# A change to a kernel

A Trainium2 kernel in Tile for eight cores. Each change is traced through the code before it is run; then its result is given, and at the end why.

## The inputs

From the reference program:

~~~python
kernel_name = 'mk_perceiver_d1_seqx_r2_2c8477'
~~~

The reference program's inputs, by name, type and shape, before any split over the cores:

~~~text
x: bfloat16 [1, 512, 512]
ctx_1024: bfloat16 [1, 8192, 512]
L0_xattn_w_sim: bfloat16 [1536]
L0_xattn_b_sim: bfloat16 [1]
L0_xattn_W_qv: bfloat16 [2048, 512]
L0_xattn_b_qv: bfloat16 [512]
L0_attn_Wq: bfloat16 [512, 1024]
L0_attn_bq: bfloat16 [1024]
L0_attn_Wk: bfloat16 [512, 256]
L0_attn_bk: bfloat16 [256]
L0_attn_Wv: bfloat16 [512, 256]
L0_attn_bv: bfloat16 [256]
L0_attn_Wo: bfloat16 [1024, 512]
L0_attn_bo: bfloat16 [512]
L0_ffn_gate_w: bfloat16 [512, 8]
L0_ffn_sh_gate: bfloat16 [512, 1024]
L0_ffn_sh_up: bfloat16 [512, 1024]
L0_ffn_sh_down: bfloat16 [1024, 512]
L0_ffn_rt_gate: bfloat16 [8, 512, 1024]
L0_ffn_rt_up: bfloat16 [8, 512, 1024]
L0_ffn_rt_down: bfloat16 [8, 1024, 512]
~~~

## The kernel

This version passes the check below. Parts that the changes do not touch are left out, as marked.

~~~python
import numpy as np
import concourse.bass as bass
from concourse import mybir
from contextlib import ExitStack
AX = ("core_a", "core_b", "hbm")
GROUPS = [list(range(8))]
BF = mybir.dt.bfloat16
F32 = mybir.dt.float32
I32 = mybir.dt.int32
ACTF = mybir.ActivationFunctionType
ALU = mybir.AluOpType
AXX = mybir.AxisListType.X
CAP = 128
WARM0 = 8
def input_shard_spec():
    return {
        "ctx_1024": (None, AX, None),
        "L0_ffn_rt_gate": (AX, None, None),
        "L0_ffn_rt_up": (AX, None, None),
        "L0_ffn_rt_down": (AX, None, None),
    }
def _consts():
    p = np.arange(128)
    ident = np.eye(128, dtype=np.float32)
    e16 = (p[:, None] % 16 == np.arange(16)[None, :]).astype(np.float32)
    ustrict = (p[:, None] < p[None, :]).astype(np.float32)
    iota = np.broadcast_to(p[None, :].astype(np.float32), (128, 128)).copy()
    expand = np.zeros((128, 128), np.float32)
    for q in range(16):
        expand[q, q::16] = 1.0
    rot = np.zeros((128, 128), np.float32)
    for m in range(128):
        if m % 64 < 32:
            rot[m + 32, m] = -1.0
        else:
            rot[m - 32, m] = 1.0
    d = 64
# ... lines 38 to 40 left out
    for s in range(8):
        pos = np.array([c * 128 + s * 16 + q for c in range(4) for q in range(16)], np.float32)
        ang = (pos[:, None] * inv[None, :]).astype(np.float32)
        cs = np.concatenate([np.cos(ang), np.cos(ang)], -1).T
        sn = np.concatenate([np.sin(ang), np.sin(ang)], -1).T
# ... lines 46 to 52 left out
def kernel(tc, ins, outs):
# ... lines 54 to 59 left out
    c_f32 = nc.inline_tensor(np.concatenate([ident_n, e16_n], axis=1).astype(np.float32), name="c_f32")
    eid_n = np.broadcast_to(np.arange(8, dtype=np.float32)[:, None, None], (8, 128, 1))
    c_rope = nc.inline_tensor(np.concatenate([rope_n.reshape(8, 128, 256), eid_n], axis=2).copy(), name="c_rope")
    c_mask = nc.inline_tensor(mask_n.astype(b16), name="c_mask")
    pid = nc.sync.partition_id()
# ... lines 65 to 68 left out
    V, A, G = nc.vector, nc.scalar, nc.gpsimd
    st = ExitStack()
    ET = mybir.EngineType
    with st, tc.manual_schedule(engines={ET.PE, ET.Activation, ET.DVE, ET.SP}):
# ... lines 73 to 79 left out
        def S(name):
            return ps_s.tile([128, 512], F32, name=name, tag="s")
        def T(name, dt=BF):
            return ps_t.tile([128, 1024 if dt == BF else 512], dt, name=name, tag="t")
        def O(name):
            return ps_o.tile([128, 512], F32, name=name, tag="o")
        dma = nc.sync.dma_start
        xt = [p1.tile([128, 512], BF, name=f"xt{c}") for c in range(4)]
        ct = [p1.tile([128, 2, 512], BF, name=f"ct{j}") for j in range(4)]
        cv = ctx.rearrange("(p j) d -> p j d", j=8)
        identt = sb.tile([128, 128], BF, name="identt")
        w12 = sb.tile([12, 128], BF, name="w12")
        dma(out=xt[0][:], in_=x[0:128, :])
        dma(out=xt[1][:], in_=x[128:256, :])
        dma(out=identt[:], in_=c_id[:, :])
        dma(out=w12[:], in_=wsim.rearrange("(k p) -> k p", p=128))
# ... lines 96 to 100 left out
        wqv = p1.tile([128, 17, 512], BF, name="wqv")
        wv_v = ins["L0_xattn_W_qv"][:, :].rearrange("(c p) n -> p c n", p=128)
        G.memset(wqv[:, 16, :], 0.0)
        xo = sb.tile([64, 512], BF, name="xo")
        w1b = p1.tile([128, 512], BF, name="w1b")
        cf = sb.tile([128, 144], F32, name="cf")
        cbf = sb.tile([128, 528], BF, name="cbf")
        dma(out=wqv[:, 4:8, :], in_=wv_v[:, 4:8, :])
        for c in range(4):
            dma(out=xo[16 * c : 16 * c + 16, :], in_=x[bass.ds(pid * 16 + c * 128, 16), :])
        dma(out=wqv[:, 8:12, :], in_=wv_v[:, 8:12, :])
        dma(out=w1b[:], in_=wsim[0:512].partition_broadcast(128))
        dma(out=cf[:], in_=c_f32[:, :])
        dma(out=cbf[:], in_=c_bf[:, :])
        dma(out=wqv[:, 0:4, :], in_=wv_v[:, 0:4, :])
        dma(out=wqv[0:1, 16, :], in_=ins["L0_xattn_b_qv"][None, :])
        dma(out=wqv[:, 12:16, :], in_=wv_v[:, 12:16, :])
        wkk = sb.tile([128, 5, 256], BF, name="wkk")
        wvv = sb.tile([128, 5, 256], BF, name="wvv")
        wq = sb.tile([128, 5, 1024], BF, name="wq")
        wkr = sb.tile([128, 5, 256], BF, name="wkr")
        wqp = sb.tile([128, 5, 1024], BF, name="wqp")
        for t_, nm, bn in ((wkk, "L0_attn_Wk", "L0_attn_bk"), (wvv, "L0_attn_Wv", "L0_attn_bv")):
            G.memset(t_[:, 4, :], 0.0)
            dma(out=t_[:, 0:4, :], in_=ins[nm][:, :].rearrange("(c p) n -> p c n", p=128))
            dma(out=t_[0:1, 4, :], in_=ins[bn][None, :])
        rope = sb.tile([128, 257], F32, name="rope")
        dma(out=rope[:], in_=c_rope[bass.ds(pid, 1), :, :].rearrange("a p f -> (a p) f"))
        ropv = rope[:, 0:256].rearrange("p (k s t) -> p k s t", k=2, s=2)
        eid = rope[:, 256:257]
        mrow = sb.tile([128, 128], BF, name="mrow")
        dma(out=mrow[:], in_=c_mask[bass.ds(pid, 1), :, :].rearrange("a p f -> (a p) f"))
        gwb = sb.tile([128, 4, 8], BF, name="gwb")
        dma(out=gwb[:], in_=ins["L0_ffn_gate_w"][:, :].rearrange("(c p) n -> p c n", p=128), allow_slow_non_contiguous=True)
        G.memset(wq[:, 4, :], 0.0)
        dma(out=wq[:, 0:4, :], in_=ins["L0_attn_Wq"][:, :].rearrange("(c p) n -> p c n", p=128))
        dma(out=wq[0:1, 4, :], in_=ins["L0_attn_bq"][None, :])
        wo = sb.tile([128, 9, 512], BF, name="wo")
        G.memset(wo[:, 8, :], 0.0)
        shg = sb.tile([128, 4, 1024], BF, name="shg")
        shu = sb.tile([128, 4, 1024], BF, name="shu")
        shd = sb.tile([128, 8, 512], BF, name="shd")
        rtg = sb.tile([128, 4, 1024], BF, name="rtg")
        rtu = sb.tile([128, 4, 1024], BF, name="rtu")
        rtd = sb.tile([128, 8, 512], BF, name="rtd")
        def load_o():
            wo_v = ins["L0_attn_Wo"][:, :].rearrange("(b h g d) n -> h d b g n", b=2, h=2, g=4)
            for hh in range(2):
                for b in range(2):
                    dma(out=wo[64 * hh : 64 * hh + 64, 4 * b : 4 * b + 4, :], in_=wo_v[hh, :, b])
            dma(out=wo[0:1, 8, :], in_=ins["L0_attn_bo"][None, :])
        def load_m(t_, src):
            v = src.rearrange("(c p) n -> p c n", p=128)
            st_ = t_.shape[1] // 4
            for j in range(0, t_.shape[1], st_):
                dma(out=t_[:, j : j + st_], in_=v[:, j : j + st_])
# ... lines 157 to 165 left out
        ones = sb.tile([128, 128], BF, name="ones")
        V.memset(ones[:], 1.0)
        wrm = sb.tile([128, 512], BF, name="wrm")
        V.memset(wrm[:], 0.0)
        def warm(n, pool=None):
            w_ = T("warmt", F32) if pool == "t" else S("warm")
            for _ in range(n):
                mm(w_[:, 0:512], lhsT=wrm[:, 0:128], rhs=wrm[:], start=True, stop=True)
        warm(WARM0)
        onesd = sb.tile([128, 128], BF, name="onesd")
        V.memset(onesd[:], 1.0 / 512.0)
        onesf = sb.tile([128, 128], F32, name="onesf")
        V.memset(onesf[:], 1.0)
        epst = sb.tile([128, 1], F32, name="epst")
        V.memset(epst[:], 1e-5)
        wf = sb.tile([128, 3, 4], F32, name="wf")
        w2f, w3f = wf[:, 1, :], wf[:, 2, :]
        gwf = sb.tile([128, 4, 8], F32, name="gwf")
        G.tensor_copy(gwf[:], gwb[:])
        e64 = sb.tile([128, 4, 64], BF, name="e64")
# ... lines 186 to 188 left out
        def rstd(out, var, P):
            A.activation(out, var, ACTF.Ln, bias=epst[0:P, :])
            A.activation(out, out, ACTF.Exp, scale=-0.5)
        def ln_stat(src, P, name):
            b6 = wk.tile([P, 6], F32, name=name + "_b6", tag="b6")
            mv = sb.tile([P, 2], F32, name=name + "_mv")
            rs = sb.tile([P, 1], F32, name=name + "_rs")
            V.bn_stats(b6[:], src)
            V.bn_aggr(mv[:], b6[:])
            return mv, rs
        def ln_rs(st_, P=128):
            rstd(st_[1][:], st_[0][:, 1:2], P)
        def ln_norm(dst, src, st_):
            V.tensor_scalar(dst, src, st_[0][:, 0:1], st_[1][:, 0:1], op0=ALU.subtract, op1=ALU.mult)
        hc = [p1.tile([128, 512], BF, name=f"hc{c}") for c in range(4)]
        gT = [p1.tile([128, 4, 256], BF, name=f"gT{h}") for h in range(2)]
        cT = [p1.tile([128, 4, 512], BF, name=f"cT{h}") for h in range(2)]
        def ctx_transpose(j2, pool, engs):
            dst = cT[j2 // 2][:, :, (j2 % 2) * 256 : (j2 % 2) * 256 + 256]
            for q_ in range(2):
                t = pool[0].tile([128, 1024], BF, name="ctp", tag=pool[1])
                for d_ in range(2):
                    for jj in range(2):
                        nc.tensor.transpose(t[:, (d_ * 2 + jj) * 128 : (d_ * 2 + jj + 1) * 128], ct[j2][:, jj, (2 * q_ + d_) * 128 : (2 * q_ + d_) * 128 + 128], ident)
                engs[q_](dst[:, 2 * q_ : 2 * q_ + 2], t[:, 0:512].rearrange("p (d k) -> p d k", d=2))
        def hc_transpose(h):
            for q_ in range(2):
                t = (ps_o if h else ps_s).tile([128, 1024], BF, name="htp", tag="o" if h else "s")
# ... lines 217 to 220 left out
                for d_ in range(2):
                    dc = 2 * q_ + d_
                    if q_ == 0:
                        V.tensor_scalar(gT[h][:, dc, :], t[:, d_ * 256 : d_ * 256 + 256], w3f[:, dc : dc + 1], w2f[:, dc : dc + 1], op0=ALU.mult, op1=ALU.add)
                    else:
                        A.activation(gT[h][:, dc, :], t[:, d_ * 256 : d_ * 256 + 256], ACTF.Identity, scale=w3f[:, dc : dc + 1], bias=w2f[:, dc : dc + 1])
        nmh = sb.tile([128, 4, 2], F32, name="nmh")
        negm = sb.tile([128, 4], F32, name="negm")
        lsum = sb.tile([128, 4], F32, name="lsum")
        lsh = sb.tile([128, 4, 2], F32, name="lsh")
        sts, pts, pTs = {}, {}, {}
        def smax(c, h):
            V.tensor_reduce(nmh[:, c, h : h + 1], sts[c, h][:], axis=AXX, op=ALU.max, negate=True)
        def smm(c, h, red=True):
            s = sts[c, h] = O("s") if c == 2 else S("s")
            for dc in range(4):
                mm(s[:], lhsT=gT[c // 2][:, dc, (c % 2) * 128 : (c % 2) * 128 + 128], rhs=cT[h][:, dc, :], start=(dc == 0), stop=(dc == 3))
            if red:
                smax(c, h)
        def sexp(c):
            V.tensor_tensor(negm[:, c : c + 1], nmh[:, c, 0:1], nmh[:, c, 1:2], op=ALU.min)
            pts[c] = [wk.tile([128, 512], BF, name=f"pt{h}", tag=f"pt{h}") for h in range(2)]
            for h in range(2):
                A.activation(pts[c][h][:], sts[c, h][:], ACTF.Exp, bias=negm[:, c : c + 1], accum_out=lsh[:, c, h : h + 1])
        def ptrans(c):
            pTs[c] = []
            for h, eng in ((0, V.tensor_copy), (1, A.copy)):
                tp = T("ptp")
                for j in range(4):
                    nc.tensor.transpose(tp[:, j * 128 : j * 128 + 128], pts[c][h][:, j * 128 : j * 128 + 128], ident)
                pT = wk.tile([128, 4, 128], BF, name=f"pT{h}", tag=f"pT{h}", bufs=3)
                eng(pT[:].rearrange("p a b -> p (a b)"), tp[:, 0:512])
                pTs[c].append(pT)
        def pv(c, sl=slice(0, 512), pool=None):
            o = (pool or O)("o")
            for j in range(8):
                mm(o[:, 0 : sl.stop - sl.start], lhsT=pTs[c][j // 4][:, j % 4, :], rhs=ct[j // 2][:, j % 2, sl], start=(j == 0), stop=(j == 7))
            return o
        a1 = sb.tile([128, 4], F32, name="a1")
        def a1_dot(c):
            junk = wk.tile([128, 512], BF, name="junk", tag="junk")
            V.scalar_tensor_tensor(junk[:], hc[c][:], 1.0, w1b[:], op0=ALU.mult, op1=ALU.mult, accum_out=a1[:, c : c + 1])
        wqb = sb.tile([128, 12], BF, name="wqb")
        wob = sb.tile([128, 9], BF, name="wob")
        wqs = sb.tile([128, 12], F32, name="wqs")
        wos = sb.tile([128, 9], F32, name="wos")
        def fold_rows(w, n, name, after=None):
            f = p1.tile([128, n, 128], F32, name=name)
            if after is not None:
                G.tensor_copy(f[:, 0, 0:1], after)
            for j in range(0, n, 4):
                e = min(j + 4, n)
                G.tensor_tensor(f[:, j:e], w[:, j:e, 0:128], w[:, j:e, 128:256], op=ALU.add)
                for d in (256, 384):
                    G.tensor_tensor(f[:, j:e], f[:, j:e], w[:, j:e, d : d + 128], op=ALU.add)
            for d in (64, 32):
                G.tensor_tensor(f[:, :, 0:d], f[:, :, 0:d], f[:, :, d : 2 * d], op=ALU.add)
            return f
        def row_sum(w, k, dst):
            junk = wk.tile([128, 512], BF, name="junka", tag="junka")
            A.activation(junk[:], w[:, k, :], ACTF.Copy, accum_out=dst)
        def wo_sum(k):
            row_sum(wo, k, wos[:, k : k + 1])
        def reorder_q(b, h, eng):
            eng(
                wqp[:, :, b * 512 : b * 512 + 512].rearrange("p k (g h d) -> p k h g d", g=4, h=2)[:, :, h],
                wq[:, :, b * 512 + h * 256 : b * 512 + h * 256 + 256].rearrange("p k (g d) -> p k g d", g=4),
            )
        fq = fold_rows(wqv[:, 4:12, :], 8, "fq")
        pt_, po_, VC, AC = (ps_t, "t"), (ps_o, "o"), V.tensor_copy, A.copy
        s0 = ln_stat(xt[0][:], 128, "lx0")
        ln_rs(s0)
# ... lines 293 to 328 left out
        msend = sb.tile([128, 4], F32, name="msend")
        V.tensor_scalar_mul(msend[:], negm[:], -1.0)
        mall = sb.tile([128, 8, 4], F32, name="mall")
        with tc.collective(replica_groups=GROUPS, shared_outs=[mall[:]], sems=1) as cc:
            inc = cc.remote_dma_broadcast_einops(mall[:], msend[:], remote_sem=cc.sems[0], repeat="R p f -> S p R f")
            cc.wait_inc(cc.sems[0], inc, acquire=[mall[:]])
        a1_dot(0)
        a1_dot(1)
        V.tensor_copy(wo[0:1, 0, 0:1], mall[0:1, 0, 0:1])
        mg = sb.tile([128, 4], F32, name="mg")
        V.tensor_reduce(mg[:], mall[:].rearrange("p r c -> p c r"), axis=AXX, op=ALU.max)
        wgt = sb.tile([128, 4], F32, name="wgt")
# ... lines 341 to 343 left out
        dma(out=shg[:, 0:2], in_=shg_v[:, 0:2])
# ... lines 345 to 347 left out
        osA = p1.tile([128, 3, 516], BF, name="osA")
        osB = p1.tile([128, 1, 516], BF, name="osB")
        V.tensor_tensor(lsum[:], lsh[:, :, 0], lsh[:, :, 1], op=ALU.add)
        lw = sb.tile([128, 4], F32, name="lw")
        V.tensor_tensor(lw[:], lsum[:], wgt[:], op=ALU.mult)
        V.tensor_scalar_mul(osA[:, 0, 0:512], o0[:], wgt[:, 0:1])
        for os_, sl in ((osA, slice(0, 3)), (osB, slice(3, 4))):
            G.memset(os_[:, :, 514:516], 0.0)
            G.tensor_copy(os_[:, :, 512], lw[:, sl])
            G.tensor_tensor(os_[:, :, 513], lw[:, sl], os_[:, :, 512], op=ALU.subtract)
        so = ln_stat(xo[:], 64, "lo")
        for k in (13, 14, 15):
# ... lines 360 to 364 left out
        M = sb.tile([128, 4], F32, name="M")
        V.tensor_tensor(M[:], mg[:], a1[:], op=ALU.add)
        mx1 = sb.tile([128, 1], F32, name="mx1")
        V.tensor_reduce(mx1[:], M[:], axis=AXX, op=ALU.max)
        ln_rs(so, 64)
        V.tensor_reduce(wqs[:, 0:8], fq[:, :, 0:32], axis=AXX, op=ALU.add)
        A.activation(osA[:, 1, 0:512], o1[:], ACTF.Copy, scale=wgt[:, 1:2])
        for k in range(3):
# ... lines 373 to 375 left out
        V.tensor_scalar_mul(wqb[:], wqs[:], 1.0 / 512.0)
        o3a = pv(3, slice(0, 256))
        tm = T("mxT", F32)
        nc.tensor.transpose(tm[0:1, 0:128], mx1[:], identf)
        o3b = pv(3, slice(256, 384))
        o3c = pv(3, slice(384, 512), S)
        mxp = sb.tile([128, 1], F32, name="mxp")
        G.memset(mxp[:], 0.0)
        V.tensor_reduce(mxp[0:1, :], tm[0:1, 0:128], axis=AXX, op=ALU.max)
        hco = sb.tile([64, 512], BF, name="hco")
# ... lines 386 to 389 left out
        fT = sb.tile([128, 17, 64], BF, name="fT")
# ... lines 391 to 397 left out
        nmx = sb.tile([128, 1], F32, name="nmx")
        V.tensor_scalar_mul(nmx[:], t[:, 0:1], -1.0)
        eb = sb.tile([128, 4], BF, name="eb")
# ... lines 401 to 403 left out
        def mean1(ks, stop=False):
            for k in ks:
                mm(mps[:, 0:64], lhsT=wqb[:, k - 4 : k - 3].to_broadcast([128, 128]), rhs=fT[:, k, :], start=False, stop=(stop and k == ks[-1]), skip_group_check=True)
        for n in range(4):
            mm(x1h[n // 2][:, (n % 2) * 64 : (n % 2) * 64 + 64], lhsT=xo[:, n * 128 : n * 128 + 128], rhs=ident[0:64, 0:64], start=(n % 2 == 0), stop=False, skip_group_check=True)
        def x1_part(ks, last=False, ns=range(4)):
            for k in ks:
                for n in ns:
                    mm(x1h[n // 2][:, (n % 2) * 64 : (n % 2) * 64 + 64], lhsT=wqv[:, k, n * 128 : n * 128 + 128], rhs=fT[:, k, :], start=False, stop=(last and k == ks[-1]), skip_group_check=True)
        x1_part([16, 0])
        orA = p1.tile([128, 3, 516], BF, name="orA")
        orB = p1.tile([128, 1, 516], BF, name="orB")
        with tc.collective(replica_groups=GROUPS, shared_outs=[orA[:], orB[:]], sems=2) as cc:
            SZ = {"S": 8, "R": 8, "q": 16}
            incA = cc.remote_dma_broadcast_einops(orA[:], osA[:], remote_sem=cc.sems[0], rearrange="R (S q) c f -> S (R q) c f", sizes=SZ)
            incB = cc.remote_dma_broadcast_einops(orB[:], osB[:], remote_sem=cc.sems[1], rearrange="R (S q) c f -> S (R q) c f", sizes=SZ)
            cc.wait_inc(cc.sems[0], incA, acquire=[orA[:]])
            cc.wait_inc(cc.sems[1], incB, acquire=[orB[:]])
        hqp = [T("hq", F32), S("hq3")]
        rl = sb.tile([128, 64], F32, name="rl")
        def hq_mm(cs):
            for c in cs:
                or_ = orB[:, 0] if c == 3 else orA[:, c]
                hq = hqp[c // 3]
                for u_ in range(2):
                    mm(hq[:, 256 + 16 * c : 272 + 16 * c], lhsT=or_[:, 512 + u_ : 513 + u_].to_broadcast([128, 128]), rhs=e16, start=(u_ == 0), stop=(u_ == 1))
                for dc in range(4):
                    mm(hq[:, dc * 64 + c * 16 : dc * 64 + c * 16 + 16], lhsT=or_[:, dc * 128 : dc * 128 + 128], rhs=e16, start=True, stop=True)
        def hq_norm(n_, h):
            sl = slice(48, 64) if h else slice(0, 48)
            w_ = sl.stop - sl.start
            hqv = hqp[h][:, 0:256].rearrange("p (d t) -> p d t", d=4)
            if n_ == 0:
                V.reciprocal(rl[:, sl], hqp[h][:, 256 + sl.start : 256 + sl.stop])
            elif n_ == 1:
                V.tensor_tensor(fT[:, 4:8, sl], hqv[:, :, sl], rl[:, sl].unsqueeze(1).to_broadcast([128, 4, w_]), op=ALU.mult)
            else:
                V.tensor_tensor(fT[:, 8:12, sl], fT[:, 4:8, sl], fT[:, 0:4, sl], op=ALU.mult)
        hq_mm((0, 1, 2))
        hq_norm(0, 0)
# ... lines 444 to 449 left out
        re = sb.tile([128, 1], F32, name="re")
        V.reciprocal(re[:], t[:, 4:5])
        hq_mm((3,))
        x1_part([1, 2, 3])
        reorder_q(0, 0, A.copy)
        A.copy(shg[0:1, 2, 0:1], orB[0:1, 0, 0:1])
        for j in (2, 3):
            dma(out=shg[:, j], in_=shg_v[:, j])
        load_m(shu, ins["L0_ffn_sh_up"][:, :])
        shd_v = ins["L0_ffn_sh_down"][:, :].rearrange("(c p) n -> p c n", p=128)
        dma(out=shd[:, 0:2], in_=shd_v[:, 0:2])
        x1b = sb.tile([128, 256], BF, name="x1b")
        for h in range(2):
            A.copy(x1b[:, 128 * h : 128 * h + 128], x1h[h][:, 0:128])
        reorder_q(0, 1, A.copy)
        hq_norm(1, 0)
        hcbar = sb.tile([128, 4], F32, name="hcbar")
# ... lines 467 to 474 left out
        reorder_q(1, 1, V.tensor_copy)
        V.tensor_reduce(wos[:, 3:4], wo[:, 3, :], axis=AXX, op=ALU.add)
        x1_part(range(4, 8))
        for dc in range(4):
# ... lines 479 to 482 left out
        mean_s = sb.tile([128, 64], F32, name="mean_s")
        A.copy(mean_s[:], mps[:, 0:64])
        for k in (7, 8):
            wo_sum(k)
        d1b = sb.tile([128, 4, 64], BF, name="d1b")
        d1 = sb.tile([128, 4, 64], F32, name="d1")
        sq1 = sb.tile([128, 4, 64], BF, name="sq1")
        hs = [slice(0, 2), slice(2, 4)]
        def cen1(dst, h):
            V.tensor_tensor(dst[:, hs[h]], x1h[h][:, 0:128].rearrange("p (c t) -> p c t", c=2), mean_s[:].unsqueeze(1).to_broadcast([128, 2, 64]), op=ALU.subtract)
        for h in range(2):
            x1_part(range(10, 16), True, (2 * h, 2 * h + 1))
# ... lines 495 to 500 left out
        x1s = sb.tile([128, 256], F32, name="x1s")
        x1T = sb.tile([128, 5, 64], BF, name="x1T")
        G.memset(x1T[:, 4, :], 1.0)
        stdb = sb.tile([128, 64], BF, name="stdb")
        rs1 = sb.tile([128, 64], F32, name="rs1")
        ln1 = sb.tile([128, 64], F32, name="ln1")
# ... lines 507 to 510 left out
        KO = [4, 0, 1, 2, 3]
# ... lines 512 to 514 left out
        def xin(kc):
            return d1b[:, kc, :] if kc < 4 else stdb[:]
        def k_mm(r, kcs):
            w_ = (wkk, wkr)[r]
            for b in range(2):
                for kc in kcs:
                    mm(kps[r][:, b * 64 : b * 64 + 64], lhsT=w_[:, kc, b * 128 : b * 128 + 128], rhs=xin(kc), start=(kc == 0 and b == 0), stop=(kc == 4), skip_group_check=True)
        def q_mm(b, kcs):
            for g in range(4):
                for kc in kcs:
                    mm(qps_[b][:, g * 64 : g * 64 + 64], lhsT=wqp[:, kc, (b * 4 + g) * 128 : (b * 4 + g) * 128 + 128], rhs=xin(kc), start=(kc == 0 and g == 0), stop=(kc == 4), skip_group_check=True)
# ... lines 526 to 539 left out
        rr = sb.tile([128, 2, 2, 64], F32, name="rr")
        def rope_rs(k):
            V.tensor_tensor(rr[:, k], ropv[:, k], rs1[:].unsqueeze(1).to_broadcast([128, 2, 64]), op=ALU.mult)
        rope_rs(0)
        G.tensor_tensor(x1T[:, 0:4, :], d1[:], rs1[:].unsqueeze(1).to_broadcast([128, 4, 64]), op=ALU.mult)
        for h in range(2):
            A.copy(x1s[:, 128 * h : 128 * h + 128], x1h[h][:, 0:128])
        for k in range(4, 7):
            wo_sum(k)
        ksend = sb.tile([128, 2, 64], BF, name="ksend")
        vsend = sb.tile([64, 256], BF, name="vsend")
        k1_ = sb.tile([128, 2, 64], F32, name="k1_")
        k2_ = sb.tile([128, 2, 64], F32, name="k2_")
# ... lines 553 to 555 left out
        rope_rs(1)
        V.tensor_tensor(ksend[:], k1_[:], k2_[:], op=ALU.add)
        qb = sb.tile([128, 2, 4, 2, 4, 16], BF, name="qb")
        G.memset(qb[:], 0.0)
        qs = sb.tile([128, 2, 256], BF, name="qs")
        qc = sb.tile([128, 2, 256], BF, name="qc")
        vps = O("vps")
        def v_mm(ns):
            for n_ in ns:
                mm(vps[0:64, 0:256], lhsT=x1T[:, KO[n_], :], rhs=wvv[:, KO[n_], :], start=(n_ == 0), stop=(n_ == 4))
        for b in range(2):
            for dst, r in ((qc, 0), (qs, 1)):
                V.tensor_tensor(dst[:, b].rearrange("p (g t) -> p g t", g=4), qps_[b][:, 0:256].rearrange("p (g t) -> p g t", g=4), rr[:, 1, r, :].unsqueeze(1).to_broadcast([128, 4, 64]), op=ALU.mult)
            v_mm((3, 4) if b else (0, 1, 2))
            mm(qrp_[b][:, 0:256], lhsT=ident, rhs=qc[:, b, :], start=True, stop=False)
            mm(qrp_[b][:, 0:256], lhsT=rotm, rhs=qs[:, b, :], start=False, stop=True)
            for hh in range(2):
                sl = slice(64 * hh, 64 * hh + 64)
                A.copy(qb[sl, b, :, hh], qrp_[b][sl, 0:256].rearrange("p (g c q) -> p c g q", g=4, c=4))
        kall = sb.tile([128, 8, 128], BF, name="kall")
        vall = sb.tile([128, 4, 256], BF, name="vall")
        with tc.collective(replica_groups=GROUPS, shared_outs=[kall[:]], sems=1) as cc:
            inc = cc.remote_dma_broadcast_einops(kall[:], ksend[:].rearrange("p b t -> p (b t)"), remote_sem=cc.sems[0], repeat="R p f -> S p R f")
            cc.wait_inc(cc.sems[0], inc, acquire=[kall[:]])
        kview = kall[:].rearrange("p r (b c q) -> p b c r q", b=2, c=4)
        sat, pat, PTt = {}, {}, {}
        def at_a(c):
            n = (c + 1) * 128
            for b in range(2):
                s = sat[c, b] = S("sa")
                mm(s[:, c * 128 : n], lhsT=expd, rhs=mrow[:], start=True, stop=False, skip_group_check=True)
                mm(s[:, 0:n], lhsT=qb[:, b, c].rearrange("p h g q -> p (h g q)"), rhs=kview[:, b, 0 : c + 1], start=False, stop=True, skip_group_check=True)
        at_a(3)
        V.tensor_copy(vsend[:], vps[0:64, 0:256])
        V.tensor_copy(shd[0:1, 2, 0:1], vsend[0:1, 0:1])
        with tc.collective(replica_groups=GROUPS, shared_outs=[vall[:]], sems=1) as cc:
            inc = cc.remote_dma_broadcast_einops(vall[:], vsend[:], remote_sem=cc.sems[0], repeat="R (c q) f -> S (R q) c f", sizes={"R": 8, "q": 16, "c": 4})
            cc.wait_inc(cc.sems[0], inc, acquire=[vall[:]])
        for j in (2, 4, 6):
            dma(out=shd[:, j : j + 2], in_=shd_v[:, j : j + 2])
        load_m(rtg, ins["L0_ffn_rt_gate"][0])
        load_m(rtu, ins["L0_ffn_rt_up"][0])
        ot = sb.tile([128, 2, 4, 64], BF, name="ot")
# ... lines 599 to 601 left out
        la0 = [sb.tile([128, 2], F32, name=f"la0_{c}") for c in range(2)]
        nms = {}
        def at_m(c):
            n = (c + 1) * 128
            for b in range(2):
                nm = nms[c, b] = wk.tile([128, 1], F32, name="nm", tag="nm", bufs=8)
                V.tensor_reduce(nm[:], sat[c, b][:, 0:n], axis=AXX, op=ALU.max, negate=True)
        def at_b(c):
            n = (c + 1) * 128
            pat[c] = [wk.tile([128, 512], BF, name=f"p_{b}", tag=f"p_{b}", bufs=3) for b in range(2)]
            for b in range(2):
                acc = {"accum_out": la0[c][:, b : b + 1]} if c < 2 else {}
                A.activation(pat[c][b][:, 0:n], sat[c, b][:, 0:n], ACTF.Exp, bias=nms[c, b][:], **acc)
        def at_n(c):
            n = (c + 1) * 128
            for b in range(2):
                V.tensor_scalar_mul(pat[c][b][:, 0:n], pat[c][b][:, 0:n], la0[c][:, b : b + 1])
        def at_c(c):
            n = (c + 1) * 128
            PTt[c] = []
            for b in range(2):
                tp = T("ptt")
                PT = wk.tile([128, 4, 128], BF, name=f"PT{b}", tag=f"PT{b}", bufs=3)
                for k in range(c + 1):
                    nc.tensor.transpose(tp[:, k * 128 : k * 128 + 128], pat[c][b][:, k * 128 : k * 128 + 128], ident)
                src = tp[:, 0:n].rearrange("p (k q) -> p k q", q=128)
                if b == 0 or c in (0, 2):
                    V.tensor_copy(PT[:, 0 : c + 1, :], src)
                else:
                    A.copy(PT[:, 0 : c + 1, :], src)
                PTt[c].append(PT)
        def at_d(c, av, la, c0, w_):
            for b in range(2):
                for hh in range(2):
                    sl = slice(64 * hh, 64 * hh + 64)
                    for dst, is_l in ((la, True), (av, False)) if la is not None else ((av, False),):
                        dv = dst[sl, 0 : 8 * w_].rearrange("p (b g c q) -> p b c g q", b=2, g=4, q=16)[:, b, c - c0]
                        for k in range(c + 1):
                            rhs = PTt[c][b][:, k, hh * 64 : hh * 64 + 64].rearrange("p (g q) -> p g q", g=4)
                            lhsT = ones[:, 0:64] if is_l else vall[:, k, (2 * b + hh) * 64 : (2 * b + hh) * 64 + 64]
                            mm(dv, lhsT=lhsT, rhs=rhs, start=(k == 0), stop=(k == c), skip_group_check=True)
        rla = sb.tile([128, 256], F32, name="rla")
# ... lines 644 to 665 left out
        at_n(0)
        at_d(1, av1, None, 1, 16)
        A.activation(rla[:], lap[:, 0:256], ACTF.Ln)
        A.activation(rla[:], rla[:], ACTF.Exp, scale=-1.0)
        at_c(0)
        warm(1)
        at_d(0, av0, None, 0, 16)
        V.tensor_tensor(ott[:, :, 32:64], avp[:, 0:256].rearrange("p (bg t) -> p bg t", t=32), rla[:].rearrange("p (bg t) -> p bg t", t=32), op=ALU.mult)
        for c, av in ((1, av1), (0, av0)):
            A.copy(ott[:, :, 16 * c : 16 * c + 16], av[:, 0:128].rearrange("p (bg t) -> p bg t", t=16))
        G.tensor_scalar_mul(wob[:], wos[:], 1.0 / 512.0)
        x2p = [S("x2p0"), S("x2p1")]
        mps2 = O("mps2")
        first = True
        for k in range(9):
            rhs = ot[:, (k - 1) // 4, (k - 1) % 4, :] if k else ones[:, 0:64]
            mm(mps2[:, 0:64], lhsT=wob[:, (k + 8) % 9 : (k + 8) % 9 + 1].to_broadcast([128, 128]), rhs=rhs, start=(k == 0), stop=(k == 8))
        g1 = sb.tile([128, 4, 64], F32, name="g1")
        V.tensor_tensor(g1[:], d1[:], mps2[:, 0:64].unsqueeze(1).to_broadcast([128, 4, 64]), op=ALU.subtract)
        for h_ in range(2):
            for k in range(9):
                rhs = ot[:, (k - 1) // 4, (k - 1) % 4, :] if k else ones[:, 0:64]
                for n in range(2):
                    mm(x2p[h_][:, n * 64 : n * 64 + 64], lhsT=wo[:, (k + 8) % 9, (2 * h_ + n) * 128 : (2 * h_ + n) * 128 + 128], rhs=rhs, start=(k == 0 and n == 0), stop=(k == 8), skip_group_check=True)
        d2b = sb.tile([128, 4, 64], BF, name="d2b")
        d2 = sb.tile([128, 4, 64], F32, name="d2")
        sq2 = sb.tile([128, 4, 64], BF, name="sq2")
        x2v = [x2p[h_][:, 0:128].rearrange("p (c t) -> p c t", c=2) for h_ in range(2)]
        for h_ in range(2):
            V.tensor_tensor(d2b[:, hs[h_]], x2v[h_], g1[:, hs[h_]], op=ALU.add)
            V.tensor_tensor(d2[:, hs[h_]], x2v[h_], g1[:, hs[h_]], op=ALU.add)
            V.tensor_tensor(sq2[:, hs[h_]], d2b[:, hs[h_]], d2b[:, hs[h_]], op=ALU.mult)
        es1.close()
        p3 = st.enter_context(tc.sbuf_pool(name="p3", bufs=1, reuse_waits="tile"))
        xrow = [p3.tile([64, 256], BF, name=f"xrow{h_}") for h_ in range(2)]
        lg = S("lg")
        def lg_mm(dcs):
            for dc in dcs:
                mm(lg[0:64, 0:8], lhsT=d2[:, dc, :], rhs=gwf[:, dc, :], start=(dc == 0), stop=(dc == 3))
        for h_ in range(2):
            t = T("xnr")
            for dc in range(2):
                nc.tensor.transpose(t[0:64, dc * 128 : dc * 128 + 128], d2b[:, 2 * h_ + dc, :], ident)
            A.copy(xrow[h_][:], t[0:64, 0:256])
            if h_ == 0:
                lg_mm((0, 1))
# ... lines 712 to 714 left out
        def shared_in(ps_, w_, i0, i1):
            for i in range(i0, i1):
                for dc in range(4):
                    mm(ps_[:, i * 64 : i * 64 + 64], lhsT=w_[:, dc, i * 128 : i * 128 + 128], rhs=d2b[:, dc, :], start=(dc == 0), stop=(dc == 3))
        lnk = p3.tile([64, 1], F32, name="lnk")
        rsk = p3.tile([64, 1], F32, name="rsk")
        stdk = p3.tile([64, 1], F32, name="stdk")
        rs2 = p3.tile([128, 64], F32, name="rs2")
# ... lines 723 to 732 left out
        x2b = p3.tile([128, 256], BF, name="x2b")
        x2s = p3.tile([128, 256], F32, name="x2s")
        x2lo = p3.tile([128, 256], BF, name="x2lo")
        for h_ in range(2):
            V.tensor_tensor(x2s[:, 128 * h_ : 128 * h_ + 128], x2p[h_][:, 0:128], x1s[:, 128 * h_ : 128 * h_ + 128], op=ALU.add)
        lgs = p3.tile([64, 8], F32, name="lgs")
        V.tensor_copy(lgs[:], lg[0:64, 0:8])
        mx8 = p3.tile([64, 8], F32, name="mx8")
        V.max(mx8[:], lgs[:])
        ix8 = p3.tile([64, 8], mybir.dt.uint32, name="ix8")
        route = p3.tile([64, 4], BF, name="route")
        G.memset(route[:], 0.0)
        z = p3.tile([64, 3], F32, name="z")
        V.tensor_scalar_mul(z[:, 0:1], mx8[:, 0:1], -1.0)
        V.tensor_copy(x2b[:], x2s[:])
        A.activation(z[:, 1:2], z[:, 0:1], ACTF.Exp, scale=rsk[:, 0:1])
        A.activation(rs2[:], st2[:, 0:64], ACTF.Ln, bias=epst[:])
        A.activation(rs2[:], rs2[:], ACTF.Exp, scale=-0.5)
        A.preload_act_table_set("silu_and_others")
        V.max_index(ix8[:], mx8[:], lgs[:])
        V.tensor_copy(route[:, 0:1], ix8[:, 0:1])
        V.tensor_scalar(z[:, 2:3], z[:, 1:2], 1.0, stdk[:, 0:1], op0=ALU.add, op1=ALU.mult)
        with nc.allow_low_precision(reason="scores travel in bf16"):
            V.reciprocal(route[:, 1:2], z[:, 2:3])
        t1 = p3.tile([128, 512], F32, name="t1")
        sth = p3.tile([128, 512], F32, name="sth")
        rs2v = rs2[:].unsqueeze(1).to_broadcast([128, 8, 64])
        V.tensor_tensor(t1[:].rearrange("p (i t) -> p i t", i=8), sg[:].rearrange("p (i t) -> p i t", i=8), rs2v, op=ALU.mult)
        A.activation(sth[:], t1[:], ACTF.Silu)
        xall = [p3.tile([128, 4, 256], BF, name=f"xall{h_}") for h_ in range(2)]
        rall = p3.tile([128, 4, 4], BF, name="rall")
        with tc.collective(replica_groups=GROUPS, shared_outs=[xall[0][:], xall[1][:], rall[:]], sems=3) as cc:
            SZ3 = {"R": 8, "q": 16, "c": 4}
            incs = [cc.remote_dma_broadcast_einops(d_[:], s_[:], remote_sem=cc.sems[n], repeat="R (c q) f -> S (R q) c f", sizes=SZ3) for n, (d_, s_) in enumerate(((xall[0], xrow[0]), (xall[1], xrow[1]), (rall, route)))]
            G.tensor_tensor(x2lo[:], x2s[:], x2b[:], op=ALU.subtract)
            for n, d_ in enumerate((xall[0], xall[1], rall)):
                cc.wait_inc(cc.sems[n], incs[n], acquire=[d_[:]])
        def shared_down(a, b):
            for ih in range(a, b):
                i, h = ih // 2, ih % 2
                mm(fb[0:64, h * 256 : h * 256 + 256], lhsT=sact[:, i, :], rhs=shd[:, i, h * 256 : h * 256 + 256], start=False, stop=False, skip_group_check=True)
        sthr = p3.tile([128, 512], F32, name="sthr")
        for h_ in range(2):
            G.tensor_tensor(sthr[:, 256 * h_ : 256 * h_ + 256].rearrange("p (i t) -> p i t", i=4), sth[:, 256 * h_ : 256 * h_ + 256].rearrange("p (i t) -> p i t", i=4), rs2v[:, 0:4], op=ALU.mult)
        A.copy(rtd[0:1, 0, 0:1], rall[0:1, 0, 0:1])
        rtd_v = ins["L0_ffn_rt_down"][0].rearrange("(c p) n -> p c n", p=128)
        for h_ in range(2):
            dma(out=rtd[:, 4 * h_ : 4 * h_ + 4], in_=rtd_v[:, 4 * h_ : 4 * h_ + 4])
        msk = p3.tile([128, 4], BF, name="msk")
        V.tensor_scalar(msk[:], rall[:, :, 0], eid, None, op0=ALU.is_equal)
        scr = p3.tile([128, 4], F32, name="scr")
        V.tensor_tensor(scr[:], rall[:, :, 1], msk[:], op=ALU.mult)
        big = p3.tile([128, 4], F32, name="big")
        V.tensor_scalar(big[:], rall[:, :, 0], eid, 4096.0, op0=ALU.not_equal, op1=ALU.mult)
        sact = p3.tile([128, 8, 64], BF, name="sact")
        def sact_half(h):
            V.tensor_tensor(sact[:, 4 * h : 4 * h + 4].rearrange("p a b -> p (a b)"), sthr[:, 256 * h : 256 * h + 256], su[:, 256 * h : 256 * h + 256], op=ALU.mult)
        fb = S("fb")
        def xr_mm():
            for dc in range(4):
                for x_ in (x2b, x2lo):
                    mm(fb[0:64, dc * 128 : dc * 128 + 128], lhsT=x_[:, dc * 64 : dc * 64 + 64], rhs=ident, start=(dc == 0 and x_ is x2b), stop=False, skip_group_check=True)
        tpos = t = S("pos")
        mm(t[:, 0:4], lhsT=ustr, rhs=msk[:], start=True, stop=False, skip_group_check=True)
        mm(t[:, 1:4], lhsT=ones[:], rhs=msk[:, 0:3], start=False, stop=False, skip_group_check=True)
        mm(t[:, 2:4], lhsT=ones[:], rhs=msk[:, 0:2], start=False, stop=False, skip_group_check=True)
        mm(t[:, 3:4], lhsT=ones[:], rhs=msk[:, 0:1], start=False, stop=True, skip_group_check=True)
        xr_mm()
        cnti = p3.tile([1, 1], I32, name="cnti")
        oh8 = p3.tile([128, 4, 8], BF, name="oh8")
        V.tensor_tensor(oh8[:], iota[:, 0:8].unsqueeze(1).to_broadcast([128, 4, 8]), rall[:, :, 0:1].to_broadcast([128, 4, 8]), op=ALU.is_equal)
        tcnt = S("cnt")
        pos = p3.tile([128, 4], F32, name="pos")
        def dispatch(k, pool, mid, before_xs, after_xs):
            sel = pool.tile([128, 4, CAP], BF, name=f"sel{k}", tag=f"sel{min(k, 1)}")
            if k:
                pk = pool.tile([128, 4], F32, name=f"pk{k}", tag=f"pk{min(k, 1)}")
                V.tensor_scalar_add(pk[:], pos[:], -float(CAP) * k)
            else:
                pk = pos
            sels = pool.tile([128, 4, CAP], BF, name=f"sels{k}", tag=f"sels{min(k, 1)}")
            for c in range(4):
                V.tensor_scalar(sels[:, c, :], iota[:, 0:CAP], pk[:, c : c + 1] if k else tpos[:, c : c + 1], scr[:, c : c + 1], op0=ALU.is_equal, op1=ALU.mult)
            if k == 0:
                V.tensor_tensor(pos[:], tpos[:, 0:4], big[:], op=ALU.add)
            before_xs()
            xs = [T("xs", F32), T("xs", F32)]
            for n_, c in enumerate((0, 1, 2, 3)):
                for dc in range(4):
                    mm(xs[dc // 2][:, (dc % 2) * CAP : (dc % 2) * CAP + CAP], lhsT=xall[dc // 2][:, c, (dc % 2) * 128 : (dc % 2) * 128 + 128], rhs=sels[:, c, :], start=(n_ == 0 and dc % 2 == 0), stop=(n_ == 3), skip_group_check=True)
            xsT = [pool.tile([128, 2, CAP], BF, name=f"xsT{k}_{h}", tag=f"xsT{min(k, 1)}_{h}") for h in range(2)]
            V.tensor_copy(xsT[0][:].rearrange("p a b -> p (a b)"), xs[0][:, 0 : 2 * CAP])
            A.copy(xsT[1][:].rearrange("p a b -> p (a b)"), xs[1][:, 0 : 2 * CAP])
            after_xs()
            actT = [pool.tile([128, 2, CAP], BF, name=f"actT{k}_{i}", tag=f"actT{min(k, 1)}_{i}") for i in range(4)]
            yp = [O("yp"), T("yp", F32)]
            def down(i2):
                for i in range(2):
                    I = i2 * 2 + i
                    for h in range(2):
                        mm(yp[h][0:CAP, 0:256], lhsT=actT[i2][:, i, :], rhs=rtd[:, I, h * 256 : h * 256 + 256], start=(I == 0), stop=(I == 7))
            for i2 in range(4):
                g, u = S("g"), S("u")
                for t_, w_ in ((g, rtg), (u, rtu)):
                    for i in range(2):
                        for dc in range(4):
                            I = i2 * 2 + i
                            mm(t_[:, i * CAP : i * CAP + CAP], lhsT=w_[:, dc, I * 128 : I * 128 + 128], rhs=xsT[dc // 2][:, dc % 2, :], start=(dc == 0), stop=(dc == 3))
                gv, uv = g[:, 0 : 2 * CAP], u[:, 0 : 2 * CAP]
                th = pool.tile([128, 2 * CAP], F32, name=f"th{k}_{i2}", tag=f"th{min(k, 1)}_{i2}")
                A.activation(th[:], gv, ACTF.Silu)
                V.tensor_tensor(actT[i2][:].rearrange("p a b -> p (a b)"), th[:], uv, op=ALU.mult)
                if i2 == 1:
                    for c in range(4):
                        V.tensor_scalar(sel[:, c, :], iota[:, 0:CAP], pk[:, c : c + 1], None, op0=ALU.is_equal)
                if i2:
                    down(i2 - 1)
            stp = T("stp")
            for c in range(4):
                nc.tensor.transpose(stp[0:CAP, c * 128 : c * 128 + 128], sel[:, c, :], ident)
            selT = pool.tile([128, 4, 128], BF, name=f"selT{k}", tag=f"selT{min(k, 1)}")
            A.copy(selT[0:CAP].rearrange("p a b -> p (a b)"), stp[0:CAP, 0:512])
            mid()
            down(3)
            y = pool.tile([128, 512], BF, name=f"y{k}", tag=f"y{min(k, 1)}")
            V.tensor_copy(y[0:CAP, 0:256], yp[0][0:CAP, 0:256])
            A.copy(y[0:CAP, 256:512], yp[1][0:CAP, 0:256])
            return selT, y
        def before_xs():
            sact_half(0)
        def after_xs():
            for c in range(4):
                mm(tcnt[0:1, 0:8], lhsT=ones[:, 0:1], rhs=oh8[:, c, :], start=(c == 0), stop=(c == 3))
            shared_down(0, 3)
            sact_half(1)
            V.tensor_reduce(cnti[:], tcnt[0:1, 0:8], axis=AXX, op=ALU.max)
        def nop():
            pass
        selT, y = dispatch(0, p3, nop, before_xs, after_xs)
        shared_down(3, 7)
        psd = [p3.tile([128, 512], BF, name=f"psd{c}") for c in range(4)]
        def unpermute(selT_, y_, add):
            for c in range(4):
                for h, eng in ((0, V.tensor_copy), (1, A.copy)):
                    sl = slice(256 * h, 256 * h + 256)
                    pp = T("pp", F32) if h else S("pp")
                    mm(pp[:, 0:256], lhsT=selT_[0:CAP, c, :], rhs=y_[0:CAP, sl], start=True, stop=True)
                    dst = psd[c][:, sl]
                    if add:
                        V.tensor_tensor(dst, dst, pp[:, 0:256], op=ALU.add)
                    else:
                        eng(dst, pp[:, 0:256])
        unpermute(selT, y, False)
        prv = [p3.tile([128, 512], BF, name=f"prv{c}") for c in range(4)]
        def exchange_partials():
            with tc.collective(replica_groups=GROUPS, shared_outs=[p_[:] for p_ in prv], sems=4) as cc:
                SZ = {"S": 8, "R": 8, "q": 16}
                incs = [cc.remote_dma_broadcast_einops(prv[c][:], psd[c][:], remote_sem=cc.sems[c], rearrange="R (S q) f -> S (R q) f", sizes=SZ) for c in range(4)]
                for c in range(4):
                    cc.wait_inc(cc.sems[c], incs[c], acquire=[prv[c][:]])
        exchange_partials()
        shared_down(7, 16)
        fsend = [[p3.tile([64, 256], BF, name=f"fsend{h}_{g}") for g in range(2)] for h in range(2)]
        fin = [[p3.tile([128, 2, 256], BF, name=f"fin{h}_{g}") for g in range(2)] for h in range(2)]
        base = p3.tile([64, 512], F32, name="base")
        def finish(again):
            rows = (slice(0, 32), slice(32, 64))
            def e64_mm(dst, c, h, first, last):
                mm(dst[0:64, h * 256 : h * 256 + 256], lhsT=e64[:, c, :], rhs=prv[c][:, h * 256 : h * 256 + 256], start=first, stop=last, skip_group_check=True)
            if not again:
                for c in range(2):
                    for h in range(2):
                        e64_mm(fb, c, h, False, c == 1)
                fp1 = O("fp1")
                for h in range(2):
                    for c in (2, 3):
                        e64_mm(fp1, c, h, c == 2 and h == 0, c == 3)
                cols = [slice(256 * h, 256 * h + 256) for h in range(2)]
                fbs = p3.tile([64, 512], F32, name="fbs")
                for h in range(2):
                    V.tensor_copy(fbs[rows[1], cols[h]], fb[rows[1], cols[h]])
                    A.copy(fsend[h][0][rows[0], :], fb[rows[0], cols[h]])
                for h in range(2):
                    V.tensor_tensor(fsend[h][1][rows[1], :], fp1[rows[1], cols[h]], fbs[rows[1], cols[h]], op=ALU.add)
                A.copy(base[rows[0], :], fb[rows[0], :])
                V.tensor_tensor(base[rows[1], :], fp1[rows[1], :], fbs[rows[1], :], op=ALU.add)
            else:
                fp = O("fp")
                for c in range(4):
                    for h in range(2):
                        e64_mm(fp, c, h, c == 0 and h == 0, c == 3)
                for g in range(2):
                    for h in range(2):
                        sl = slice(256 * h, 256 * h + 256)
                        V.tensor_tensor(fsend[h][g][rows[g], :], fp[rows[g], sl], base[rows[g], sl], op=ALU.add)
            PC = [(h, g) for g in range(2) for h in range(2)]
            with tc.collective(replica_groups=GROUPS, shared_outs=[fin[h][g][:] for h, g in PC], sems=4) as cc:
                incs = [cc.remote_dma_broadcast_einops(fin[h][g][:], fsend[h][g][rows[g], :], remote_sem=cc.sems[n], repeat="R (c q) f -> S (R q) c f", sizes={"R": 8, "q": 16, "c": 2}) for n, (h, g) in enumerate(PC)]
                for n, (h, g) in enumerate(PC):
                    cc.wait_inc(cc.sems[n], incs[n], acquire=[fin[h][g][:]])
            for h, g in PC:
                dma(out=outs[0][0][256 * g : 256 * g + 256, 256 * h : 256 * h + 256].rearrange("(c p) d -> p c d", p=128), in_=fin[h][g][:])
        finish(False)
        peak = nc.values_load(cnti[0:1, 0:1], min_val=0, max_val=512)
        with tc.If(peak > CAP):
            unpermute(*dispatch(1, p3, nop, nop, nop), False)
            with tc.If(peak > 2 * CAP):
                for k in range(2, (512 + CAP - 1) // CAP):
                    unpermute(*dispatch(k, p3, nop, nop, nop), True)
            exchange_partials()
            finish(True)
~~~

## The check

Each version is built for the chip and then run in the instruction-level simulator with its race detector on. The run must end, and the outputs must be finite and agree with the reference within bounds. A version can fail by a data race, a semaphore race, a deadlock, NaN or inf, wrong values, a read of memory that it has not written, or a refusal by the build. The simulator fills memory that was never written with NaN and refuses most reads of bytes that still belong to an earlier tile. Tile gives a tile its slot at its first write; tiles of one tag take their slots in the order in which the code first writes them, while other ready work may be reordered; a deadlock over slots is found when the kernel is built. The race detector takes semaphore waits and drains, with what follows from them, as order. Queue order serves between TensorE's matmuls and transposes, except in the row-tile case below; on another engine it does not order a compute instruction's write after an earlier compute instruction's read, whatever the distance. It also counts as data races, when nothing orders them, two engines on one PSUM bank and 32-partition quadrant, reads included; two matmuls from different row tiles of one tiling mode into one bank and quadrant; and two Pool instructions in which different Q7 cores both read or both write the same 16 partitions, the cores being counted from each operand's start partition. A wait on an engine's compute instruction covers its earlier compute instructions. Most reads of SBUF or PSUM bytes last written under another tensor's name are refused, padding included.

## Change 1, to the kernel above

~~~diff
--- before.py
+++ after.py
@@ -892,8 +892,10 @@
                     cc.wait_inc(cc.sems[c], incs[c], acquire=[prv[c][:]])
         exchange_partials()
         shared_down(7, 16)
-        fsend = [[p3.tile([64, 256], BF, name=f"fsend{h}_{g}") for g in range(2)] for h in range(2)]
-        fin = [[p3.tile([128, 2, 256], BF, name=f"fin{h}_{g}") for g in range(2)] for h in range(2)]
+        fsend0 = p3.tile([64, 512], BF, name="fsend0")
+        fin0 = p3.tile([128, 2, 512], BF, name="fin0")
+        fsend = [[None, p3.tile([64, 256], BF, name=f"fsend{h}")] for h in range(2)]
+        fin = [[None, p3.tile([128, 2, 256], BF, name=f"fin{h}")] for h in range(2)]
         base = p3.tile([64, 512], F32, name="base")
         def finish(again):
             rows = (slice(0, 32), slice(32, 64))
@@ -909,12 +911,11 @@
                         e64_mm(fp1, c, h, c == 2 and h == 0, c == 3)
                 cols = [slice(256 * h, 256 * h + 256) for h in range(2)]
                 fbs = p3.tile([64, 512], F32, name="fbs")
-                for h in range(2):
-                    V.tensor_copy(fbs[rows[1], cols[h]], fb[rows[1], cols[h]])
-                    A.copy(fsend[h][0][rows[0], :], fb[rows[0], cols[h]])
+                A.copy(fsend0[rows[0], :], fb[rows[0], :])
+                V.tensor_copy(fbs[:], fb[0:64, :])
                 for h in range(2):
                     V.tensor_tensor(fsend[h][1][rows[1], :], fp1[rows[1], cols[h]], fbs[rows[1], cols[h]], op=ALU.add)
-                A.copy(base[rows[0], :], fb[rows[0], :])
+                A.copy(base[rows[0], :], fbs[rows[0], :])
                 V.tensor_tensor(base[rows[1], :], fp1[rows[1], :], fbs[rows[1], :], op=ALU.add)
             else:
                 fp = O("fp")
@@ -924,14 +925,14 @@
                 for g in range(2):
                     for h in range(2):
                         sl = slice(256 * h, 256 * h + 256)
-                        V.tensor_tensor(fsend[h][g][rows[g], :], fp[rows[g], sl], base[rows[g], sl], op=ALU.add)
-            PC = [(h, g) for g in range(2) for h in range(2)]
-            with tc.collective(replica_groups=GROUPS, shared_outs=[fin[h][g][:] for h, g in PC], sems=4) as cc:
-                incs = [cc.remote_dma_broadcast_einops(fin[h][g][:], fsend[h][g][rows[g], :], remote_sem=cc.sems[n], repeat="R (c q) f -> S (R q) c f", sizes={"R": 8, "q": 16, "c": 2}) for n, (h, g) in enumerate(PC)]
-                for n, (h, g) in enumerate(PC):
-                    cc.wait_inc(cc.sems[n], incs[n], acquire=[fin[h][g][:]])
-            for h, g in PC:
-                dma(out=outs[0][0][256 * g : 256 * g + 256, 256 * h : 256 * h + 256].rearrange("(c p) d -> p c d", p=128), in_=fin[h][g][:])
+                        V.tensor_tensor(fsend[h][1][rows[1], :] if g else fsend0[rows[0], sl], fp[rows[g], sl], base[rows[g], sl], op=ALU.add)
+            PC = [(0, fin0, fsend0[rows[0], :], slice(0, 512))] + [(1, fin[h][1], fsend[h][1][rows[1], :], slice(256 * h, 256 * h + 256)) for h in range(2)]
+            with tc.collective(replica_groups=GROUPS, shared_outs=[dst[:] for _, dst, _, _ in PC], sems=len(PC)) as cc:
+                incs = [cc.remote_dma_broadcast_einops(dst[:], src, remote_sem=cc.sems[n], repeat="R (c q) f -> S (R q) c f", sizes={"R": 8, "q": 16, "c": 2}) for n, (g, dst, src, sl) in enumerate(PC)]
+                for n, (g, dst, src, sl) in enumerate(PC):
+                    cc.wait_inc(cc.sems[n], incs[n], acquire=[dst[:]])
+            for g, dst, src, sl in PC:
+                dma(out=outs[0][0][256 * g : 256 * g + 256, sl].rearrange("(c p) d -> p c d", p=128), in_=dst[:])
         finish(False)
         peak = nc.values_load(cnti[0:1, 0:1], min_val=0, max_val=512)
         with tc.If(peak > CAP):
~~~

### Trace

1. The hunks in order.
 - Hunk 1 (allocations) replaces the four `fsend` tiles [64, 256] and four `fin` tiles [128, 2, 256] by `fsend0` [64, 512], `fin0` [128, 2, 512], and two comprehension tiles each, named `f"fsend{h}"` and `f"fin{h}"`. All are in pool `p3` (`bufs=1`), and none has a `tag=`.
 - Hunk 2 (`finish`, first pass): one ScalarE copy fills `fsend0` rows 0-31 from PSUM tile `fb`. One VectorE copy now fills all 64 rows of `fbs`. `base` rows 0-31 come from `fbs` instead of `fb`.
 - Hunk 3 (second pass and collective): the group-0 output becomes `fsend0[rows[0], sl]`. The collective has three sends, three semaphores and three shared outs. Three output DMAs replace four.

2. The PSUM reads of hunk 2. `fb = S("fb")` is one bank, [128, 512] F32. `xr_mm` writes `fb[0:64, dc*128 : dc*128+128]` for dc = 0..3, so all 512 columns of partitions 0-63 are written. `shared_down` and `e64_mm(fb, c, h, False, c == 1)` add into the same range.
 Is `V.tensor_copy(fbs[:], fb[0:64, :])` a read of unwritten rows? No: 64 rows by 512 columns are covered. ScalarE and VectorE both read this bank in quadrant 0, which the Trainium skill's PSUM page calls a collision if simultaneous. Tile's bank tracking serializes two engines on one bank of a tensor, so the pair is ordered.

3. `A.copy(base[rows[0], :], fbs[rows[0], :])` reads SBUF F32 rows 0-31. Those rows are written by `V.tensor_copy(fbs[:], ...)` just above, under the same name, and Tile adds the cross-engine wait. `fbs[rows[1], ...]` is read by both VectorE adds; rows 32-63 are in the same copy. Operands starting at partition 32 stay in one quadrant for `fp1`, `fbs` and the output. This hunk holds by itself.

4. The collective's shapes. Send 0 is `fsend0[rows[0], :]`, [32, 512], under `"R (c q) f -> S (R q) c f"` with c = 2, q = 16, R = 8. The destination is [128, 2, 512], which `fin0` has. Sends 1 and 2 are [32, 256] into [128, 2, 256].
 With `sems=len(PC)` = 3, n runs 0, 1, 2, and each wait uses its own `cc.sems[n]` and `incs[n]`. No semaphore is shared by two sends.

5. The output DMAs. The first entry writes rows 0-255, columns 0-511, from `fin0`. The second writes rows 256-511, columns 0-255. The third writes rows 256-511, columns 256-511. All 512 by 512 elements are covered once. In the second pass, `fsend0[rows[0], sl]` for h = 0, 1 covers both column halves, so the values are those of the old layout.

6. The names in hunk 1, expanded by hand.
 - `fsend0 = p3.tile([64, 512], BF, name="fsend0")`.
 - Comprehension h = 0: `name=f"fsend{h}"` gives "fsend0" again. h = 1 gives "fsend1".
 - `fin0 = p3.tile(..., name="fin0")`. Comprehension h = 0 gives "fin0" again, h = 1 gives "fin1".
 The old names were `fsend0_0`, `fsend0_1`, `fsend1_0`, `fsend1_1`, all distinct, and likewise for `fin`.
 So two tiles of different shape in `p3` are named "fsend0", and two are named "fin0".

7. Does a repeated name matter when no tag is given? Tiles of one tag share the pool's `bufs` slots, and the default tag is the name the tile goes by. The kernel confirms that the explicit name counts rather than one Python variable. `psd = [p3.tile([128, 512], BF, name=f"psd{c}") for c in range(4)]` comes from one call site in a one-buffer pool, and all four tiles are live together until `exchange_partials`. They need four slots, and only their names differ.
 A repeated name as such is not refused: `wk.tile(..., name="junk", tag="junk")` is called once per `a1_dot`. A different shape is no refusal either, since a slot is sized to the largest tile of its tag. So "fsend0" is one slot of 1024 bytes per partition for two tiles, and "fin0" is one slot of 2048 bytes for two tiles.

8. Could the two "fsend0" tiles take turns in that slot? First writes in code order in `finish(False)`:
 - `A.copy(fsend0[rows[0], :], fb[rows[0], :])` takes the slot for the wide tile.
 - `V.tensor_tensor(fsend[h][1][rows[1], :], ...)` at h = 0 is the first write of the narrow tile and needs the same slot.
 The slot becomes free only when the wide tile is released, which depends on all its accessors. Those include the send in the collective, `cc.remote_dma_broadcast_einops(dst[:], src, ...)` with `src = fsend0[rows[0], :]`, traced after the VectorE add. They also include the writes and the send in `finish(True)` inside `tc.If(peak > CAP)`, which is traced whether or not it is taken at run time.
 The VectorE add must therefore wait for instructions of `finish(True)`. The rows differ (0-31 against 32-63), but a slot belongs to a whole tile, so the disjoint rows do not help.

9. Does the wait close into a cycle? The `finish(True)` accesses to `fsend0` come after `finish(False)` in code order, and VectorE is named in `tc.manual_schedule`. The write `fsend0[rows[0], sl]` in `finish(True)` is a VectorE instruction behind the blocked VectorE add, and it also needs `base`, whose rows 32-63 are written after that add. The add waits for the release, the release waits for the later VectorE write, and that write waits behind the add. The cycle is closed on every schedule.

10. The "fin0" slot, briefly. `shared_outs=[dst[:] for _, dst, _, _ in PC]` needs the wide `fin0` and `fin[0][1]` in one collective. The wide tile is read by the output DMA after that collective, so its release comes later than the first write of `fin[0][1]`. Even without the `If`, this pair could not share one slot. It is a second cycle of the same kind.

11. Would this show as wrong values or a stale read rather than a block? Tile gives a slot only after the earlier tile's release, so the narrow tile never overlays live bytes. Space is not the matter either: the shared slots shrink what `p3` needs.

12. Weighing. The arithmetic, shapes, semaphores and PSUM reads of hunks 2 and 3 hold. The fault is the collision of `name="fsend0"` with `f"fsend{h}"` at h = 0, and of `name="fin0"` with `f"fin{h}"`, in a one-buffer pool. The `fsend0` pair is met first, at the VectorE add in `finish(False)`. The forecast is a slot deadlock that the build finds before anything is simulated. The remaining doubt is whether the default tag follows the explicit name, which step 7 supports from the `psd` line.

Verdict before the run: it deadlocks (chance of passing: 4 in 100).

### Result

The version deadlocked.

~~~text
concourse.bass_interp.DeadlockException: Deadlock detected!
Tile fin0_1602 (needed by I-1621, InstRemoteDMABroadcastHostgenTriggerAnt from kernel.py::930) is waiting for a slot of tag 'fin0' (without tag= or offset=, a tile's tag is its name) of pool 'p3' (bufs=1); all of that tag's slots are held by fin0_1599.
Tile fsend0_1600 (needed by I-1617, InstTensorTensor from kernel.py::917) is waiting for a slot of tag 'fsend0' (without tag= or offset=, a tile's tag is its name) of pool 'p3' (bufs=1); all of that tag's slots are held by fsend0_1598.
If the tiles on a line above must be live at the same time, raise bufs= for their tag or give some of them another tag.
Core 0, ins I-1618, InstTensorTensor from kernel.py::917 deadlocked waiting for instruction I-1617, InstTensorTensor from kernel.py::917 to start in instruction I-1618
Core 0, ins I-1620, InstTensorTensor from kernel.py::919 deadlocked waiting for instruction I-1618, InstTensorTensor from kernel.py::917 to start in instruction I-1620
Core 0, ins I-1620, InstTensorTensor from kernel.py::919 deadlocked waiting for instruction I-1617, InstTensorTensor from kernel.py::917 to start in instruction I-1620
Core 0, ins I-1623, InstRemoteDMABroadcastHostgenTriggerAnt from kernel.py::931 deadlocked waiting for instruction I-1621, InstRemoteDMABroadcastHostgenTriggerAnt from kernel.py::930 to complete in instruction I-1623
Core 0, ins I-1624, InstRemoteDMABroadcastHostgenTriggerAnt from kernel.py::931 deadlocked waiting for instruction I-1621, InstRemoteDMABroadcastHostgenTriggerAnt from kernel.py::930 to complete in instruction I-1624
Core 0, ins I-1624, InstRemoteDMABroadcastHostgenTriggerAnt from kernel.py::931 deadlocked waiting for instruction I-1617, InstTensorTensor from kernel.py::917 to complete in instruction I-1624
[cut]
~~~

## Trying a fix

Steps 6 to 10 found it: fsend0_1600, needed by I-1617 at line 917, waits on fsend0_1598; fin0_1602, needed by I-1621 where line 930 opens the collective, waits on fin0_1599. The cut message names only these slots. Both narrow pairs need names distinct from the wide tiles.

~~~diff
--- before.py
+++ after.py
@@ -895,6 +895,6 @@
         fsend0 = p3.tile([64, 512], BF, name="fsend0")
         fin0 = p3.tile([128, 2, 512], BF, name="fin0")
-        fsend = [[None, p3.tile([64, 256], BF, name=f"fsend{h}")] for h in range(2)]
-        fin = [[None, p3.tile([128, 2, 256], BF, name=f"fin{h}")] for h in range(2)]
+        fsend = [[None, p3.tile([64, 256], BF, name=f"fsendn{h}")] for h in range(2)]
+        fin = [[None, p3.tile([128, 2, 256], BF, name=f"finn{h}")] for h in range(2)]
         base = p3.tile([64, 512], F32, name="base")
         def finish(again):
~~~

Six distinct names give six slots, so neither narrow tile waits for a wide one. Per partition the send tiles need 1024 + 2 * 512 = 2048 bytes and the receive tiles 2048 + 2 * 1024 = 4096, the totals of the kernel that passed. What remains is a fault that the build's stop hid, in the wide send or the two reads of fb; the three sends keep separate semaphores and full coverage, so a pass is likely. Chance of passing: 93 in 100.

The patched version passed the check.

The run confirms that distinct names for the narrow send and receive tiles remove the deadlock, and that nothing it hid fails the check; the patched version was not run on a chip. The two renames were tried together, so neither is proven alone to be needed. The patch cures the fault and gives up no part of the change: the wide send, the three semaphores and the three output DMAs all stay.

## Why change 1 failed

The deciding rule is the message's own: "without tag= or offset=, a tile's tag is its name". In pool `p3`, tiles with `bufs=1` and without `tag=` or `offset=` that must be live together therefore need distinct names. The earlier names, `fsend{h}_{g}` and `fin{h}_{g}`, were all distinct, so each of those eight tiles had its own slot before the change.

On a chip. The build stops while the instructions are being ordered, so no program exists and nothing reaches a chip.

The trace in hindsight. The trace's forecast was right. Steps 6 to 8 decided it: the names expanded by hand, the tag taken from the explicit name, and the slot held until all accessors are done.

The message states that the default tag is the tile's name, which removes the doubt left in step 12.

Step 9's loop through `finish(True)` is plausible, but its remark on `base` gives it no support: the write `fsend0[rows[0], sl]` reads `base[rows[0], sl]`, rows 0-31, which the ScalarE copy from `fbs` writes, and not rows 32-63. The message as printed does not name the `finish(True)` write. Step 10's second pair is confirmed by the `fin0` line.

To carry over. When tiles in a `bufs=1` pool are renamed or merged, expand every f-string name by hand and check that no two tiles that must be live together get the same name, since without `tag=` or `offset=` the name is the tag.
